# A change to a kernel

A Trainium2 kernel in raw Bass. Each change is traced through the code before it is run; then its result is given, and at the end why.

## The inputs

The reference program's inputs, by name, type and shape:

~~~text
x: float32 [50000, 96]
src: int32 [50000]
dst: int32 [50000]
edge_attr_32: float32 [50000, 32]
L0_gnn_W: float32 [96, 96]
L0_gnn_b: float32 [96]
L1_gnn_W1_msg: float32 [96, 96]
L1_gnn_W1_edge: float32 [32, 96]
L1_gnn_W1_root: float32 [96, 96]
L1_gnn_b1: float32 [96]
L1_gnn_W2_msg: float32 [96, 96]
L1_gnn_W2_edge: float32 [32, 96]
L1_gnn_W2_root: float32 [96, 96]
L1_gnn_b2: float32 [96]
L2_gnn_W: float32 [96, 96]
L2_gnn_b: float32 [96]
L3_gnn_W: float32 [96, 96]
L3_gnn_att_src: float32 [96]
L3_gnn_att_dst: float32 [96]
L3_gnn_bias: float32 [96]
~~~

## The kernel

This version passes the check below. Parts that the changes do not touch are left out, as marked.

~~~python
import numpy as np
import concourse.bass as bass
from concourse import mybir
from contextlib import ExitStack
F32 = mybir.dt.float32
I32 = mybir.dt.int32
F16 = mybir.dt.float16
ALU = mybir.AluOpType
ACT = mybir.ActivationFunctionType
D = 96
DE = 32
# ... lines 12 to 17 stand in the diff
EP = NP
NCH = (K + Q - 1) // Q
FIX = K
TR = EP + 128
YW = D + 2
COUNT, ROW = D, D + 1
# ... lines 24 to 29 stand in the diff
LEAK_ATT = 0.2
assert N_NODES == N_EDGES and (NCH - 1) * Q < K <= NCH * Q and K < 1 << BITS
class Kept:
    pass
class Stage(ExitStack):
    def __init__(self, nc):
        super().__init__()
        self.nc, self.sems = nc, []
    def sem(self, name):
        self.sems.append(self.enter_context(self.nc.semaphore(name)))
        return self.sems[-1]
def tiles(c):
    return min(Q, K - c * Q) if c < NCH else 1
def cols(c):
    first = c * Q if c < NCH else FIX
    return slice(first, first + tiles(c))
# ... lines 46 to 49 left out
STARTS = [b * Q for b in range(NCH - 1)] + [NCH * Q - 8, NCH * Q - 4, NCH * Q - 2, K, K + 1]
NL = len(STARTS) - 2
def width(c):
    return STARTS[c + 1] - STARTS[c]
def span(c):
    return slice(STARTS[c], STARTS[c + 1])
def part_of(table, c):
    if c < NL:
        return table[0:EP, :].rearrange("(p k) d -> p k d", p=128)[:, span(c), :]
    return table[EP:TR, :].rearrange("(p k) d -> p k d", k=1)
def place(G, c):
    slot, first = STARTS[c] // Q % G.shape[1], STARTS[c] % Q
    return G[:, slot, first:first + width(c), :]
# ... lines 63 to 75 stand in the diff
    return [step] if 0 <= step < NL else [NL] if step == NL + late else []
def kept_in(s, slots):
    return sum(STARTS[c] // Q % slots == s for c in range(NL))
def rounds(n, s, of):
    return (n - s + of - 1) // of
# ... lines 81 to 84 left out
    for first, last in zip(firsts, lasts):
# ... lines 86 to 102 left out
def norm_stats(dve, tile_of, n, st, mv, u, done):
# ... lines 104 to 108 left out
    last.then_inc(done, 1)
def norm_shift(dve, mv, rstd, shift, u, n, done):
    dve.scalar_tensor_tensor(shift[:, u, 0:n], mv[:, u, 0:n, 0], -1.0, rstd[:, u, 0:n],
                             ALU.mult, ALU.mult).then_inc(done, 1)
# ... lines 113 to 117 left out
def segment_kernel(nc, x, src_k, dst_ext, dst_before, starts, edge_k, W0, b0, W1m, W1e, W1r, b1, W2m, W2e, W2r, b2,
                   Wg, bg, Wa, att, ba, out):
    ctx = ExitStack()
    with ctx:
        def sb(name, shape, dt=F32):
            return ctx.enter_context(nc.sbuf_tensor(name, shape, dt))
        def sem(name):
            return ctx.enter_context(nc.semaphore(name))
        dram = lambda name, shape: nc.dram_tensor(name, shape, F32).ap()
        xs = dram("xs", (NP, YW))
        t1, r1 = dram("t1", (TR, D)), dram("r1", (TR, D))
        t2, r2 = dram("t2", (TR, D)), dram("r2", (TR, D))
        t3 = dram("t3", (TR, 2 * D))
# ... lines 131 to 136 stand in the diff
        k.ident = sb("ident", [128, 128])
        k.before = sb("before", [128, 128])
        k.iota_lo = sb("iota_lo", [128, KP], F16)
        k.iota_hi = sb("iota_hi", [128, 128], F16)
        k.pid = sb("pid", [128, 1])
# ... lines 142 to 144 left out
        k.src = sb("src", [128, K], I32)
        k.nidx = sb("nidx", [128, K + 1], I32)
        k.dstf = sb("dstf", [128, K])
        k.next_same = sb("next_same", [128, K])
        k.dead = sb("dead", [128, K])
# ... lines 150 to 152 left out
        k.carry_from = sb("carry_from", [128, 128])
        k.carry_into = sb("carry_into", [128, 128])
        k.through = sb("through", [D, 128])
# ... lines 156 to 167 stand in the diff
        layer1(nc, k, fourth, third, "b", t2, r2, h1b, edge_k, W2e, (t3,), None)
        k.own = sb("own", [128, K + 1, 2])
        third.close()
# ... lines 171 to 177 stand in the diff
        def sb(name, shape, dt=F32):
            return ctx.enter_context(nc.sbuf_tensor("nu_" + name, shape, dt))
        def ps(name):
            return ctx.enter_context(nc.psum_tensor("nu_" + name, [128, 512], F32))
        def sem(name):
            return stage.sem("nu_" + name)
# ... lines 184 to 192 left out
        lo = sb("lo", [128, K])
        t = sb("t", [128, K])
        ti = sb("ti", [128, K], I32)
# ... lines 196 to 199 left out
        hot_lo = sb("hot_lo", [128, 2, Q, KP], F16)
        hot_hi = sb("hot_hi", [128, 2, Q, 128], F16)
        half_all = sb("half_all", [128, 1])
        nid = sb("nid", [128, K])
        summed = sb("summed", [128, K])
        zero_nodes = sb("zero_nodes", [128, K])
# ... lines 206 to 211 stand in the diff
        consts = sem("consts")
        zeroed = sem("zeroed")
# ... lines 214 to 218 left out
        tallied = sem("tallied")
        padded = sem("padded")
        start_known = sem("start_known")
        row_sums = sem("row_sums")
        row_offs = sem("row_offs")
# ... lines 224 to 229 stand in the diff
        def _(sp):
            sp.dma_start(dcur[:, :], flat(1)).then_inc(k.dst_in, 16)
            sp.dma_start(dnext[:, :], flat(2)).then_inc(k.dst_in, 16)
# ... lines 233 to 241 stand in the diff
                      allow_small_or_imprecise_dtypes=True).then_inc(consts, 1)
            pool.iota(k.iota_hi[:, :], [[1, 128]], base=0, channel_multiplier=0,
# ... lines 244 to 246 left out
            pool.iota(k.pid[:, :], [[1, 1]], base=0, channel_multiplier=1,
# ... lines 248 to 251 left out
            pool.memset(k.ident[:, :], 0.0).then_inc(zeroed, 1)
            pool.wait_ge(zeroed, 2)
            pool.affine_select(out=k.before[:, :], in_=k.before[:, :], compare_op=ALU.is_gt, fill=0.0,
# ... lines 255 to 260 stand in the diff
            pool.indirect_dma_start(E[:, :], None, windows_of,
                                    bass.IndirectOffsetOnAxis(first_free[:, 0:1], 1)).then_inc(windows, 16)
        @block.vector
        def _(dve):
# ... lines 265 to 285 left out
            dve.tensor_scalar(from_lo[:, :], lo[:, :], -1.0, 0.5, ALU.mult, ALU.add).then_inc(keyed, 1)
# ... lines 287 to 309 left out
            for c in range(NCH):
                if c >= 2:
                    dve.wait_ge(tallied, c - 1)
# ... lines 313 to 323 left out
            dve.wait_ge(tallied, NCH)
# ... lines 325 to 345 left out
        def _(act):
            act.wait_ge(consts, 7)
            act.wait_ge(keyed, 1)
            for c in range(NCH):
                if c >= 2:
                    act.wait_ge(tallied, c - 1)
                for q in range(EXACT, tiles(c)):
                    made = act.activation(hot_lo[:, c % 2, q, :], k.iota_lo[:, :], ACT.Sign,
                                          bias=from_lo[:, c * Q + q:c * Q + q + 1])
                made.then_inc(upto_ready, 1)
        @block.tensor
        def _(pe):
# ... lines 358 to 360 left out
            for c in range(NCH):
# ... lines 362 to 366 left out
                for q in range(EXACT, tiles(c)):
                    done = pe.matmul(psU[:, 0:KP], hot_hi[:, c % 2, q, :], hot_lo[:, c % 2, q, :],
                                     start=c == 0 and q == EXACT, stop=c == NCH - 1 and q == tiles(c) - 1)
                done.then_inc(tallied, 1)
            pe.wait_ge(row_sums, 1)
            pe.matmul(psO[:, 1:2], k.before[:, :], summed[:, K - 1:K], start=True, stop=True).then_inc(row_offs, 1)
def entry(nc, k, stage, x, dst_before, starts, xs, b0):
    RING = 8
# ... lines 375 to 381 stand in the diff
            return ctx.enter_context(nc.sbuf_tensor("en_" + name, shape, dt))
        def ps(name, banks=1):
            return ctx.enter_context(nc.psum_tensor("en_" + name, [128, banks * 512], F32))
        def sem(name):
            return stage.sem("en_" + name)
        dprev = sb("dprev", [128, 1], I32)
        ends = sb("ends", [128, 2, 128], I32)
        f = sb("f", [128, K + 1])
        s_hi = sb("s_hi", [128, K])
        s_from = sb("s_from", [128, K])
        hi = sb("hi", [128, K + 1])
        lo = sb("lo", [128, K + 1])
# ... lines 394 to 416 stand in the diff
        consts = sem("consts")
        keyed = sem("keyed")
        s_signs = sem("s_signs")
        s_hot = sem("s_hot")
# ... lines 421 to 432 stand in the diff
        x_out = [sem(f"x_out{u}") for u in range(YRING)]
        placed = [k.sem(f"en_placed{s}") for s in range(RING)]
        block = ctx.enter_context(nc.Block())
        @block.sync
        def _(sp):
            sp.dma_start(dprev[:, :], dst_before).then_inc(loaded, 16)
            sp.dma_start(ends[:, 0, :], starts[0:1, :].to_broadcast([128, 128])).then_inc(loaded, 16)
            sp.dma_start(ends[:, 1, :], starts[1:2, :].to_broadcast([128, 128])).then_inc(loaded, 16)
            sp.dma_start(b0r[:, :], b0.to_broadcast([128, D])).then_inc(loaded, 16)
            def load(c):
                u = c % YRING
                if c >= YRING:
                    sp.wait_ge(x_out[u], 16 * (c // YRING))
                sp.dma_start(y[:, u, 0:tiles(c), 0:D], rows(x, c)).then_inc(x_in[u], 16)
            for c in range(YRING - 1):
                load(c)
            for c in range(NCH):
                sp.wait_ge(scaled, c + 1)
                sp.wait_ge(headed, c + 1)
                sp.dma_start(rows(xs, c), y[:, c % YRING, 0:tiles(c), :]).then_inc(x_out[c % YRING], 16)
                if c + YRING - 1 < NCH:
                    load(c + YRING - 1)
            for u in range(YRING):
                sp.wait_ge(x_out[u], 16 * rounds(NCH, u, YRING))
        @block.gpsimd
        def _(pool):
            pool.memset(after[:, :], 1.0).then_inc(consts, 1)
# ... lines 460 to 466 stand in the diff
                    pool.wait_ge(s_tallied, NHOT)
                    pool.wait_ge(tallied, NHOT + 1)
                for q in range(tiles(c)):
                    at = cols(c).start + q
                    pool.indirect_dma_start(k.O[:, at, :], None, x,
                                            bass.IndirectOffsetOnAxis(k.nidx[:, at:at + 1], 0))\
# ... lines 473 to 478 stand in the diff
            dve.drain()
# ... lines 480 to 485 stand in the diff
            dve.tensor_tensor(k.cont[:, 1:K], k.dstf[:, 1:K], k.dstf[:, 0:K - 1], ALU.is_equal)
            dve.memset(k.cont[:, 0:1], 0.0)
# ... lines 488 to 497 left out
            dve.tensor_tensor(k.dead[:, :], f[:, 0:K], t[:, 0:K], ALU.mult)
            dve.drain()
            dve.tensor_tensor(k.lastok[:, :], t[:, 0:K], k.dead[:, :], ALU.subtract)
            dve.scalar_tensor_tensor(hi[:, 0:K], k.dead[:, :], 1.0, k.iota_lo[:, 0:K], ALU.mult, ALU.mult,
                                     accum_out=dcol[:, :])
# ... lines 503 to 508 stand in the diff
            dve.drain()
            dve.scalar_tensor_tensor(hi[:, 0:K], hi[:, 0:K], 1.0, row[:, :], ALU.add, ALU.mult)
            dve.scalar_tensor_tensor(hi[:, FIX:FIX + 1], hi[:, FIX:FIX + 1], 1.0, k.has_dead[:, :],
# ... lines 512 to 515 left out
            for c in range(NHOT + 1):
                u, n = c % 2, hots(c)
                at = slice(hot_at(c), hot_at(c) + n)
                alike = lambda keys: (iota_hi.unsqueeze(1).to_broadcast([128, n, 128]),
                                      keys[:, at].unsqueeze(2).to_broadcast([128, n, 128]), ALU.is_equal)
                if c < NHOT:
                    if c >= 2:
                        dve.wait_ge(s_tallied, c - 1)
                    dve.tensor_tensor(hot_s_hi[:, u, 0:n, :], *alike(s_hi)).then_inc(s_hot, 1)
                if c >= 2:
# ... lines 526 to 566 stand in the diff
            dve.scalar_tensor_tensor(k.carry_into[:, :], ends[:, 1, :], k.dstf[:, 0:1], after[:, :],
                                     ALU.is_equal, ALU.mult)
            dve.memset(shifted[:, 0:1], 0.0)
            dve.tensor_tensor(shifted[:, 1:128], ends[0:D, 1, 0:127], ends[0:D, 0, 1:128], ALU.is_equal)
            dve.tensor_tensor(k.through[:, :], ends[0:D, 0, :], ends[0:D, 1, :], ALU.is_equal)
            dve.drain()
# ... lines 573 to 582 stand in the diff
            for c in range(NHOT + 1):
                u, n = c % 2, hots(c)
                if c < NHOT:
                    if c >= 2:
                        act.wait_ge(s_tallied, c - 1)
                    for q in range(n):
                        made = act.activation(hot_s_lo[:, u, q, :], k.iota_lo[:, :], ACT.Sign,
                                              bias=s_from[:, c * HOT + q:c * HOT + q + 1])
                    made.then_inc(s_signs, 1)
# ... lines 592 to 607 stand in the diff
                u, n = c % 2, hots(c)
# ... lines 609 to 628 stand in the diff
    with ctx:
        def sb(name, shape, dt=F32):
            return ctx.enter_context(nc.sbuf_tensor("l0_" + name, shape, dt))
        def ps(name, banks):
            return ctx.enter_context(nc.psum_tensor("l0_" + name, [128, banks * 512], F32))
# ... lines 634 to 639 stand in the diff
        inv = sb("inv", [128, 4, Q])
        st = sb("st", [128, Q, 6])
# ... lines 642 to 647 left out
        psS, psX, psN, psP = ps("psS", 1), ps("psX", 1), ps("psN", 2), ps("psP", 4)
        N = psN[:, :].rearrange("p (q d) -> p q d", q=Q)
# ... lines 650 to 656 stand in the diff
        chained = sem("chained")
        carried = sem("carried")
        counted = sem("counted")
        turned_s = sem("turned_s")
# ... lines 661 to 664 left out
        rooted = sem("rooted")
# ... lines 666 to 675 left out
        block = ctx.enter_context(nc.Block())
        @block.sync
        def _(sp):
            clear(sp, old.sems)
            sp.dma_start(w0[:, :], W0).then_inc(weights, 16)
# ... lines 681 to 687 stand in the diff
                c = t - 2
                if c >= 0:
                    u, n = c % 2, width(c)
                    sp.wait_ge(taken, c + 1)
                    sp.dma_start(part_of(t1, c), tr_out[:, u, 0:n, 0:D]).then_inc(stored[u], 16)
                    sp.dma_start(part_of(r1, c), tr_out[:, u, 0:n, D:2 * D]).then_inc(stored[u], 16)
            for u in range(2):
# ... lines 695 to 701 stand in the diff
                    pool.wait_ge(counted, c - SLOTS + 1)
                    pool.wait_ge(chained, c - SLOTS + 2)
                    pool.wait_ge(kept[s], 16 * (c // SLOTS))
                for q in range(width(c)):
                    at = STARTS[c] + q
                    pool.indirect_dma_start(tile(c)[:, q, :], None, xs,
                                            bass.IndirectOffsetOnAxis(k.src[:, at:at + 1], 0))\
                        .then_inc(gathered.of(c), 16)
            for s in range(SLOTS):
                pool.wait_ge(kept[s], 16 * kept_in(s, SLOTS))
            pool.indirect_dma_start(F[:, 0, :], None, hist, bass.IndirectOffsetOnAxis(k.hrow[:, 0:1], 0))\
                .then_inc(headed, 16)
        @block.vector
# ... lines 715 to 724 stand in the diff
                    if at:
                        before = S[:, q - 1, 0:ROW] if q else tile(c - 1)[:, width(c - 1) - 1, 0:ROW]
                        done = dve.scalar_tensor_tensor(S[:, q, 0:ROW], before, k.cont[:, at:at + 1],
                                                        S[:, q, 0:ROW], ALU.mult, ALU.add)
                        if q < width(c) - 1:
                            dve.drain()
                done.then_inc(chained, 1)
            def close():
                dve.wait_ge(carried, 1)
                dve.wait_ge(headed, 16)
# ... lines 735 to 740 stand in the diff
                if c < NL:
                    dve.tensor_tensor(v, v, k.lastok[:, span(c)], ALU.mult)
                    dve.drain()
                dve.wait_ge(mixed, c + 1)
                for q in range(n):
                    at = STARTS[c] + q
# ... lines 747 to 751 left out
            def factors(c):
                u, n = c % 2, width(c)
                dve.wait_ge(rooted, c + 1)
# ... lines 755 to 757 left out
            for t in range(LAST + 1):
                if t < NL:
                    chain(t)
                if 1 <= t < NL + 2:
                    join(t - 1)
# ... lines 763 to 768 stand in the diff
                act.wait_ge(chained, c + 1)
                if c >= 4:
                    act.wait_ge(joined, c - 3)
                act.activation(inv[:, c % 4, 0:width(c)], tile(c)[:, :, COUNT], ACT.Sqrt).then_inc(counted, 1)
            def root(c):
                u, n = c % 2, width(c)
                act.wait_ge(measured, c + 1)
                act.activation(rstd[:, u, 0:n], mv[:, u, 0:n, 1], ACT.Sqrt, bias=k.eps[:, :]).then_inc(rooted, 1)
# ... lines 777 to 780 left out
            def copy(c, i, psum, to, turned, multiplied, copied):
                part = parts(c)[i]
                lanes = slice(part[0] * 128, (part[-1] + 1) * 128)
                act.wait_ge(turned, fours(c) + i + 1)
                if c >= 2:
                    act.wait_ge(multiplied, c - 1)
                act.activation(to[0:D, c % 2, lanes], psum[0:D, 0:len(part) * 128], ACT.Copy).then_inc(copied, 1)
            def take(c):
# ... lines 789 to 798 left out
                else:
                    act.activation(tr_out[:, u, 0, :], P[:, 0, 0:2 * D], ACT.Copy).then_inc(taken, 1)
            act.wait_ge(ready, 1)
            for t in range(LAST + 1):
# ... lines 803 to 814 left out
                if t == NL + 1:
                    copy(NL, 0, psS, sT, turned_s, mixed, copied_s)
                    count(NL)
                    root(NL)
                    apply(NL)
# ... lines 820 to 826 stand in the diff
                    pe.wait_ge(copied, fours(c) + i)
                turn(pe, psum, lambda q: tile_of(part[q]), len(part), k.ident).then_inc(turned, 1)
            def turn_s(c, i):
                pe.wait_ge(chained, c + 1)
                turn_half(c, i, psS, lambda q: tile(c)[:, q, 0:D], copied_s, turned_s)
# ... lines 832 to 834 left out
            def mix(c):
                pe.wait_ge(copied_s, fours(c + 1))
# ... lines 837 to 841 left out
            def multiply(c):
                pe.wait_ge(copied_x, fours(c + 1))
# ... lines 844 to 865 left out
def layer1(nc, k, stage, old, name, table, root_rows, hist, edge_k, We, to, node):
    first = name == "a"
    SLOTS = 4
    HELD = 3
    ctx = ExitStack()
    with ctx:
        def sb(tag, shape, dt=F32):
            return ctx.enter_context(nc.sbuf_tensor(f"l1{name}_{tag}", shape, dt))
        def ps(tag, banks):
            return ctx.enter_context(nc.psum_tensor(f"l1{name}_{tag}", [128, banks * 512], F32))
        def sem(tag):
            return stage.sem(f"l1{name}_{tag}")
# ... lines 878 to 884 left out
        if first:
# ... lines 886 to 889 left out
            psT, psP = ps("psT", 2), ps("psP", 4)
# ... lines 891 to 902 left out
        weights = sem("weights")
        ready = sem("ready")
        gathered = Landed(k, f"l1{name}", SLOTS)
        kept = [sem(f"kept{s}") for s in range(SLOTS)]
# ... lines 907 to 912 left out
        chained = sem("chained")
# ... lines 914 to 918 left out
        if first:
            turned, copied, multiplied = sem("turned"), sem("copied"), sem("multiplied")
            taken_t, taken_r = sem("taken_t"), sem("taken_r")
        else:
            measured, rooted, factored, normed = sem("measured"), sem("rooted"), sem("factored"), sem("normed")
            relued, exped, weighted = sem("relued"), sem("exped"), sem("weighted")
        tile = lambda c: place(G, c) if c < NL else F[:, :, :]
        V = lambda c: E[STARTS[c] // Q % WAYS][:, STARTS[c] % Q:STARTS[c] % Q + width(c), 0:D]
        LAST = NL + 1
        block = ctx.enter_context(nc.Block())
        @block.sync
        def _(sp):
            clear(sp, old.sems)
            sp.dma_start(we[:, :], We).then_inc(weights, 16)
            if first:
                Wm, Wr, b = node
                sp.dma_start(w[0:D, 0:D], Wm).then_inc(weights, 16)
                sp.dma_start(w[0:D, D:2 * D], Wr).then_inc(weights, 16)
                sp.dma_start(w[D:D + 1, D:2 * D], b).then_inc(weights, 16)
            def load(c):
# ... lines 939 to 942 left out
                if c >= HELD:
                    sp.wait_ge(turned if first else joined, c - HELD + 1)
# ... lines 945 to 955 left out
            def keep(h):
                sp.wait_ge(chained, h + 1)
                sp.dma_start(part_of(hist, h), tile(h)).then_inc(kept[STARTS[h] // Q % SLOTS], 16)
# ... lines 959 to 991 left out
        def _(dve):
# ... lines 993 to 996 left out
            def chain(c):
                S = tile(c)
                by = S if first else V(c)
# ... lines 1000 to 1009 left out
                for q in range(width(c)):
                    at = STARTS[c] + q
                    if at:
                        before = S[:, q - 1, :] if q else tile(c - 1)[:, width(c - 1) - 1, :]
                        done = dve.scalar_tensor_tensor(S[:, q, :], before, k.restart[:, at:at + 1], by[:, q, :],
# ... lines 1015 to 1125 left out
        def _(pe):
            pe.wait_ge(weights, 64 if first else 16)
            pe.wait_ge(ready, 1)
            def edges(c):
# ... lines 1130 to 1136 left out
                for a in range(0, width(c), 4):
# ... lines 1138 to 1142 left out
                    for i in range(n):
                        part = edge[:, at // 4, (at % 4 + i) * 128:(at % 4 + i + 1) * 128]
# ... lines 1145 to 1174 left out
def layer2(nc, k, stage, old, table, hist, t4, Wg, bg, Wa, att, ba):
    SLOTS = 3
    W2 = 2 * D
    ctx = ExitStack()
    with ctx:
        def sb(name, shape, dt=F32):
            return ctx.enter_context(nc.sbuf_tensor("l2_" + name, shape, dt))
        def ps(name, banks):
            return ctx.enter_context(nc.psum_tensor("l2_" + name, [128, banks * 512], F32))
        def sem(name):
            return stage.sem("l2_" + name)
# ... lines 1186 to 1201 left out
        psT, psX, psN, psP = ps("psT", 2), ps("psX", 2), ps("psN", 2), ps("psP", 2)
# ... lines 1203 to 1210 left out
        weights = sem("weights")
# ... lines 1212 to 1214 left out
        gathered = Landed(k, "l2", SLOTS)
        kept = [sem(f"kept{s}") for s in range(SLOTS)]
        headed = k.sem("l2_headed")
        chained = sem("chained")
# ... lines 1219 to 1227 left out
        rooted = sem("rooted")
# ... lines 1229 to 1237 left out
        LATE = 0
        LAST = NL + LATE + 6
        block = ctx.enter_context(nc.Block())
# ... lines 1241 to 1276 left out
        def _(dve):
# ... lines 1278 to 1284 left out
            def chain(c):
                S = tile(c)
                dve.wait_ge(gathered.of(c), gathered.by(c))
                dve.drain()
                for q in range(width(c)):
                    at = STARTS[c] + q
                    if at:
                        before = S[:, q - 1, :] if q else tile(c - 1)[:, width(c - 1) - 1, :]
                        done = dve.scalar_tensor_tensor(S[:, q, :], before, k.cont[:, at:at + 1], S[:, q, :],
# ... lines 1294 to 1444 left out
def layer3(nc, k, stage, t4, hist, out):
    SLOTS = 4
# ... lines 1447 to 1449 left out
    with ctx:
        def sb(name, shape, dt=F32):
            return ctx.enter_context(nc.sbuf_tensor("l3_" + name, shape, dt))
        def ps(name):
            return ctx.enter_context(nc.psum_tensor("l3_" + name, [128, 512], F32))
        def sem(name):
            return stage.sem("l3_" + name)
# ... lines 1457 to 1485 left out
        gathered = Landed(k, "l3", SLOTS)
        kept = [sem(f"kept{s}") for s in range(SLOTS)]
# ... lines 1488 to 1492 left out
        scaled = sem("scaled")
        exped = sem("exped")
        chained = sem("chained")
# ... lines 1496 to 1499 left out
        turned = sem("turned")
# ... lines 1501 to 1508 left out
        rooted = sem("rooted")
# ... lines 1510 to 1514 left out
        block = ctx.enter_context(nc.Block())
# ... lines 1516 to 1562 left out
        def _(dve):
# ... lines 1564 to 1579 left out
            def score(c):
                u, at, n = c % 2, STARTS[c], width(c)
                S = tile(c)
# ... lines 1583 to 1607 left out
            def chain(c):
                S, u = tile(c), c % 2
                dve.wait_ge(scaled, c + 1)
                for q in range(width(c)):
                    if c or q:
                        before = S[:, q - 1, 0:W3] if q else tile(c - 1)[:, width(c - 1) - 1, 0:W3]
                        done = dve.scalar_tensor_tensor(S[:, q, 0:W3], before, ex[:, u, 0, q:q + 1], S[:, q, 0:W3],
# ... lines 1615 to 1756 left out
def kernel(**inputs):
# ... lines 1758 to 1761 left out
    def put(name, array):
        arrays[name] = np.ascontiguousarray(array)
        return nc.dram_tensor(name, arrays[name].shape, mybir.dt.from_np(arrays[name].dtype),
                              kind="ExternalInput").ap()
    src, dst = (np.concatenate([np.asarray(inputs[name]), np.full(EP - N_EDGES, N_NODES, np.int32)])
# ... lines 1767 to 1770 left out
    dst_ext = np.concatenate([np.full(1, -1, np.int32), dst, np.full(1, NP, np.int32)])
    starts = np.stack([dst.reshape(128, K)[:, 0], dst.reshape(128, K)[:, K - 1]])
    attr = np.concatenate([np.asarray(inputs["edge_attr_32"]), np.zeros((EP - N_EDGES, DE), np.float32)])
    weights = {}
# ... lines 1775 to 1778 left out
        weights[name] = a.reshape(1, D) if a.ndim == 1 else a
# ... lines 1780 to 1788 left out
~~~

## The check

Each version is built for the chip and then run in the instruction-level simulator with its race detector on. The run must end, and the outputs must be finite and agree with the reference within bounds. A version can fail by a data race, a semaphore race, a deadlock, NaN or inf, wrong values, a read of memory that it has not written, or a refusal by the build. The simulator fills memory that was never written with NaN and refuses most reads of bytes that still belong to an earlier tile. The race detector takes semaphore waits and drains, with what follows from them, as order. Queue order serves between TensorE's matmuls and transposes, except in the row-tile case below; on another engine it does not order a compute instruction's write after an earlier compute instruction's read, whatever the distance. It also counts as data races, when nothing orders them, two engines on one PSUM bank and 32-partition quadrant, reads included; two matmuls from different row tiles of one tiling mode into one bank and quadrant; and two Pool instructions in which different Q7 cores both read or both write the same 16 partitions, the cores being counted from each operand's start partition. A wait on an engine's compute instruction covers its earlier compute instructions. Most reads of SBUF or PSUM bytes last written under another tensor's name are refused, padding included.

## Change 1, to the kernel above

~~~diff
--- before.py
+++ after.py
@@ -12,6 +12,8 @@
 Q = 8
 N_NODES = 50000
 N_EDGES = 50000
+RAW = 8
+LATE = 43
 K = 391
 KP = K + K % 2
 NP = 128 * K
@@ -24,6 +26,7 @@
 BITS = 9
 BIG = 1.0e38
 FAR = 1 << 20
+WHOLE = 1.5 * (1 << 23)
 LN_EPS = 1e-5
 MSG_EPS = 1e-7
 LEAK = 0.01
@@ -63,13 +66,14 @@
 def fours(c):
     return sum((width(i) + 3) // 4 for i in range(c))
 class Landed:
-    def __init__(self, k, name, slots):
+    def __init__(self, k, name, slots, first=0):
+        self.first = first
         self.slots = [k.sem(f"{name}_gathered{s}") for s in range(slots)]
         self.late = [k.sem(f"{name}_late{c}") for c in range(NCH, NL)]
     def of(self, c):
         return self.slots[c % len(self.slots)] if c < NCH else self.late[c - NCH]
     def by(self, c):
-        return 16 * (c // len(self.slots) * Q + width(c)) if c < NCH else 16 * width(c)
+        return 16 * ((c - self.first) // len(self.slots) * Q + width(c)) if c < NCH else 16 * width(c)
 def entering(step):
     return range(NCH - 1, NL) if step == NCH - 1 else range(step, min(step + 1, NCH - 1))
 def due(step, late):
@@ -131,6 +135,7 @@
         t4 = dram("t4", (TR, D + 2))
         h0, h1, h2, h3 = (dram(f"h{i}", (EP, w)) for i, w in enumerate((YW, D, 2 * D, YW)))
         h1b = dram("h1b", (EP, D))
+        xraw = dram("xraw", (128 * RAW * Q, D))
         k = Kept()
         k.sem = sem
         first, second, third, fourth, fifth = (ctx.enter_context(Stage(nc)) for _ in range(5))
@@ -156,12 +161,13 @@
         k.has_dead = sb("has_dead", [128, 1])
         k.no_carry = sb("no_carry", [128, 1])
         k.hrow = sb("hrow", [128, 1], I32)
+        k.raw_factor = sb("raw_factor", [128, RAW * Q])
         k.dst_in = sem("dst_in")
         k.src_in = sem("src_in")
-        numbering(nc, k, first, src_k, dst_ext)
+        numbering(nc, k, first, src_k, dst_ext, x, xraw)
         k.O = sb("O", [128, K + 1, D])
         entry(nc, k, first, x, dst_before, starts, xs, b0)
-        layer0(nc, k, second, first, xs, h0, t1, r1, W0, W1m, W1r, b1)
+        layer0(nc, k, second, first, x, xraw, xs, h0, t1, r1, W0, b0, W1m, W1r, b1)
         first.close()
         layer1(nc, k, third, second, "a", t1, r1, h1, edge_k, W1e, (t2, r2), (W2m, W2r, b2))
         second.close()
@@ -171,7 +177,7 @@
         layer2(nc, k, fifth, fourth, t3, h2, t4, Wg, bg, Wa, att, ba)
         fourth.close()
         layer3(nc, k, fifth, t4, h3, out)
-def numbering(nc, k, stage, src_k, dst_ext):
+def numbering(nc, k, stage, src_k, dst_ext, x, xraw):
     EXACT = 3
     ctx = ExitStack()
     with ctx:
@@ -206,6 +212,7 @@
         fp = sb("fp", [128, 1])
         first_free = sb("first_free", [128, 1], I32)
         E = sb("E", [128, K])
+        raw = sb("raw", [128, RAW, Q, D])
         psC, psU, psO = ps("psC"), ps("psU"), ps("psO")
         table = nc.dram_tensor("nu_table", (NP + K, 1), F32).ap()
         windows_of = table[0:NP, :].rearrange("(p k) d -> p (k d)", p=128)
@@ -224,6 +231,9 @@
         listed = sem("listed")
         in_table = sem("in_table")
         windows = k.sem("nu_windows")
+        raw_in = [k.sem(f"nu_raw_in{h}") for h in range(2)]
+        raw_out = sem("raw_out")
+        raw_half = lambda h: range(h * RAW // 2, (h + 1) * RAW // 2)
         block = ctx.enter_context(nc.Block())
         flat = lambda at: dst_ext[at:at + EP].rearrange("(p j) -> p j", p=128)
         @block.sync
@@ -233,9 +243,14 @@
             sp.dma_start(k.src[:, :], src_k).then_inc(k.src_in, 16)
             sp.wait_ge(consts, 3)
             sp.dma_start(table[NP:NP + K, :].rearrange("(p k) d -> p (k d)", p=1), nid[0:1, :]).then_inc(padded, 16)
-            sp.wait_ge(k.src_in, 16)
+            raw_rows = xraw.rearrange("(p c q) d -> p c q d", p=128, q=Q)
+            for h in range(2):
+                part = slice(raw_half(h)[0], raw_half(h)[-1] + 1)
+                sp.wait_ge(raw_in[h], 16 * Q * len(raw_half(h)))
+                sp.dma_start(raw_rows[:, part, :, :], raw[:, part, :, :]).then_inc(raw_out, 16)
             sp.wait_ge(listed, 1)
             sp.dma_start(table[0:NP, :].rearrange("(p k) d -> p (k d)", p=128), zero_nodes[:, :]).then_inc(in_table, 16)
+            sp.wait_ge(raw_out, 32)
         @block.gpsimd
         def _(pool):
             pool.iota(k.iota_lo[:, :], [[1, KP]], base=0, channel_multiplier=0,
@@ -255,6 +270,14 @@
                                base=0, pattern=[[1, 128]], channel_multiplier=-1).then_inc(consts, 1)
             pool.affine_select(out=k.ident[:, :], in_=k.ident[:, :], compare_op=ALU.not_equal, fill=1.0,
                                base=0, pattern=[[-1, 128]], channel_multiplier=1).then_inc(consts, 1)
+            pool.wait_ge(k.src_in, 16)
+            for h in range(2):
+                for c in raw_half(h):
+                    for q in range(Q):
+                        at = c * Q + q
+                        pool.indirect_dma_start(raw[:, c, q, :], None, x,
+                                                bass.IndirectOffsetOnAxis(k.src[:, at:at + 1], 0))\
+                            .then_inc(raw_in[h], 16)
             pool.wait_ge(start_known, 1)
             pool.wait_ge(padded, 16)
             pool.wait_ge(in_table, 16)
@@ -375,7 +398,10 @@
     HOT = 4
     NHOT = (K + HOT - 1) // HOT
     YRING = 4
-    HELD_BACK = NCH - 7
+    HELD_BACK = 36
+    TILES = RAW * Q
+    GROUPS = TILES // HOT
+    LOOKS = 3
     ctx = ExitStack()
     with ctx:
         def sb(name, shape, dt=F32):
@@ -394,23 +420,32 @@
         t = sb("t", [128, K + 1])
         ti = sb("ti", [128, K + 1], I32)
         dcol = sb("dcol", [128, 1])
+        pid_1 = sb("pid_1", [128, 1])
         after = sb("after", [128, 128])
         shifted = sb("shifted", [D, 128])
         row = sb("row", [128, K])
         inv_out = sb("inv_out", [128, K])
         b0r = sb("b0r", [128, D])
+        ident_16 = sb("ident_16", [128, 128], F16)
+        s_lo = sb("s_lo", [128, TILES])
+        found = sb("found", [128, 2, TILES])
+        picked = sb("picked", [128, LOOKS, KP], F16)
+        table = sb("table", [128, 2, 2, KP], F16)
+        low_bits = sb("low_bits", [128, K], I32)
         y = sb("y", [128, YRING, Q, YW])
-        spare = k.O[:, HELD_BACK * Q:K, :].rearrange("p a b -> p (a b)")
+        spare = k.O[:, HELD_BACK * Q:LATE * Q, :].rearrange("p a b -> p (a b)")
+        turned_hi = k.O[:, LATE * Q:K, :].rearrange("p a b -> p (a b)")[:, 0:TILES * 64].bitcast(F16)
         halves = lambda at, n: spare[:, at // 2:(at + n) // 2].bitcast(F16)
         width = 2 * HOT * KP
         hots = lambda c: min(HOT, K - c * HOT) if c < NHOT else 1
         hot_at = lambda c: c * HOT if c < NHOT else FIX
         hot_s_lo = halves(0, width).rearrange("p (u q j) -> p u q j", u=2, q=HOT)
         hot_lo = halves(width, width).rearrange("p (u q j) -> p u q j", u=2, q=HOT)
-        hot_s_hi, hot_hi, hot_hi_p, hot_hi_k = (
+        hot_s_hi, hot_hi, hot_hi_p = (
             halves(2 * width + i * 2 * HOT * 128, 2 * HOT * 128).rearrange("p (u q j) -> p u q j", u=2, q=HOT)
-            for i in range(4))
-        psS, psA, psB, psI, psC = ps("psS"), ps("psA"), ps("psB"), ps("psI"), ps("psC")
+            for i in range(3))
+        psS, psA, psB, psI, psC, psT = ps("psS"), ps("psA"), ps("psB"), ps("psI"), ps("psC"), ps("psT")
+        psL = [ps("psL0"), ps("psL1")]
         iota_lo, iota_hi = psI[:, 0:KP // 2].bitcast(F16), psI[:, KP // 2:KP // 2 + 64].bitcast(F16)
         factor, b0p = psC[:, 0:K], psC[:, K:K + D]
         loaded = sem("loaded")
@@ -421,12 +456,18 @@
         s_tallied = sem("s_tallied")
         hot = sem("hot")
         weighted_p = sem("weighted_p")
-        weighted_k = sem("weighted_k")
+        weighted_lo = sem("weighted_lo")
         tallied = sem("tallied")
+        ident_ready = sem("ident_ready")
+        src_turned = sem("src_turned")
+        src_copied = sem("src_copied")
+        tabled = sem("tabled")
+        spread = sem("spread")
+        looked = sem("looked")
+        raw_rooted = sem("raw_rooted")
         floored = sem("floored")
         rooted = sem("rooted")
         placed_rows = sem("placed_rows")
-        copied_b = sem("copied_b")
         x_in = [sem(f"x_in{u}") for u in range(YRING)]
         scaled = sem("scaled")
         headed = sem("headed")
@@ -460,7 +501,7 @@
             pool.wait_ge(consts, 1)
             pool.affine_select(out=after[:, :], in_=after[:, :], compare_op=ALU.is_gt, fill=0.0,
                                base=0, pattern=[[-1, 128]], channel_multiplier=1).then_inc(consts, 1)
-            for c in range(NCH + 1):
+            for c in range(LATE):
                 if c >= RING:
                     pool.wait_ge(placed[c % RING], 128 * (c // RING))
                 if c == HELD_BACK:
@@ -473,6 +514,8 @@
                         .then_inc(placed[c % RING], 16)
         @block.vector
         def _(dve):
+            dve.tensor_copy(ident_16[:, :], k.ident[:, :]).then_inc(ident_ready, 1)
+            dve.memset(table[:, :, :, :], 0.0)
             dve.tensor_copy(psI[:, 0:KP // 2], k.iota_lo[:, :].bitcast(F32))
             dve.tensor_copy(psI[:, KP // 2:KP // 2 + 64], k.iota_hi[:, :].bitcast(F32))
             dve.tensor_copy(f[:, 0:K], k.src[:, :])
@@ -480,6 +523,7 @@
             split(dve, f[:, 0:K], s_hi[:, :], lo[:, 0:K], t[:, 0:K], ti[:, 0:K])
             dve.drain()
             dve.tensor_scalar(s_from[:, :], lo[:, 0:K], -1.0, 0.5, ALU.mult, ALU.add).then_inc(keyed, 1)
+            dve.tensor_copy(s_lo[:, :], lo[:, 0:TILES])
             dve.wait_ge(loaded, 64)
             dve.wait_ge(consts, 2)
             dve.tensor_tensor(k.no_carry[:, :], k.dstf[:, 0:1], dprev[:, :], ALU.is_equal)
@@ -503,6 +547,7 @@
             dve.scalar_tensor_tensor(lo[:, 0:K], k.dead[:, :], 1.0, k.dead[:, :], ALU.mult, ALU.mult,
                                      accum_out=k.has_dead[:, :])
             dve.tensor_scalar(row[:, :], k.dead[:, :], -1.0, 1.0, ALU.mult, ALU.add)
+            dve.tensor_scalar(pid_1[:, :], k.pid[:, :], 1.0, None, ALU.add)
             dve.tensor_copy(f[:, :], k.nidx[:, :])
             dve.drain()
             split(dve, f[:, :], hi[:, :], lo[:, :], t[:, :], ti[:, :])
@@ -526,41 +571,24 @@
                     dve.wait_ge(tallied, c - 1)
                 dve.tensor_tensor(hot_hi[:, u, 0:n, :], *alike(hi)).then_inc(hot, 1)
                 for q in range(n):
-                    dve.tensor_scalar(hot_lo[:, u, q, :], iota_lo, lo[:, at.start + q:at.start + q + 1],
-                                      None, ALU.is_equal)
-                dve.drain()
-                column = iota_lo if c < NHOT else k.pid
-                at = at if c < NHOT else slice(0, 1)
-                dve.tensor_tensor(hot_hi_k[:, u, 0:n, :], hot_hi[:, u, 0:n, :],
-                                  column[:, at].unsqueeze(2).to_broadcast([128, n, 128]), ALU.mult)\
-                   .then_inc(weighted_k, 1)
+                    weight = float(c * HOT + q + 1) if c < NHOT else pid_1[:, 0:1]
+                    made = dve.tensor_scalar(hot_lo[:, u, q, :], iota_lo, lo[:, at.start + q:at.start + q + 1],
+                                             weight, ALU.is_equal, ALU.mult)
+                made.then_inc(weighted_lo, 1)
+            def write_table(i, values):
+                dve.tensor_copy(ti[:, 0:K], values)
+                dve.drain()
+                dve.tensor_scalar(low_bits[:, :], ti[:, 0:K], 255, None, ALU.bitwise_and)
+                dve.drain()
+                dve.tensor_copy(table[:, i, 1, 0:K], low_bits[:, :])
+                dve.tensor_tensor(table[:, i, 0, 0:K], values, low_bits[:, :], ALU.subtract).then_inc(tabled, 1)
+            def look(n):
+                i, tile = n // TILES, n % TILES
+                dve.wait_ge(spread, n + 1)
+                dve.scalar_tensor_tensor(picked[:, n % LOOKS, 0:K], k.iota_lo[:, 0:K], s_lo[:, tile:tile + 1], psL[n % 2][:, 0:K],
+                                         ALU.is_equal, ALU.mult, accum_out=found[:, i, tile:tile + 1])\
+                   .then_inc(looked, 1)
             dve.memset(y[:, :, :, COUNT:COUNT + 1], 1.0)
-            dve.wait_ge(s_tallied, NHOT)
-            dve.tensor_copy(t[:, 0:K], psS[:, 0:K])
-            dve.drain()
-            dve.tensor_tensor(inv_out[:, 1:K], t[:, 1:K], t[:, 0:K - 1], ALU.subtract)
-            dve.tensor_tensor(inv_out[:, 0:1], t[:, 0:1], t[:, K - 1:K], ALU.add)
-            dve.drain()
-            dve.tensor_scalar(inv_out[:, :], inv_out[:, :], 0.5, 1.0, ALU.mult, ALU.max).then_inc(floored, 1)
-            dve.wait_ge(rooted, 1)
-            dve.reciprocal(factor, inv_out[:, :])
-            dve.tensor_copy(b0p, b0r[:, :])
-            dve.wait_ge(tallied, NHOT + 1)
-            dve.wait_ge(copied_b, 1)
-            dve.drain()
-            dve.scalar_tensor_tensor(row[:, :], psA[:, 0:K], float(K), row[:, :], ALU.mult, ALU.add)\
-               .then_inc(placed_rows, 1)
-            for c in range(NCH + 1):
-                if c < NCH:
-                    u = c % YRING
-                    dve.wait_ge(x_in[u], 16 * (c // YRING + 1))
-                    n = tiles(c)
-                    dve.tensor_tensor(y[:, u, 0:n, 0:D], y[:, u, 0:n, 0:D],
-                                      factor[:, cols(c)].unsqueeze(2).to_broadcast([128, n, D]),
-                                      ALU.mult).then_inc(scaled, 1)
-                dve.wait_ge(placed[c % RING], 128 * (c // RING) + 16 * tiles(c))
-                dve.tensor_tensor(k.O[:, cols(c), :], k.O[:, cols(c), :],
-                                  b0p.unsqueeze(1).to_broadcast([128, tiles(c), D]), ALU.add)
             dve.tensor_tensor(k.hrow[:, :], dcol[:, :], k.pid_k[:, :], ALU.add)
             dve.scalar_tensor_tensor(k.carry_from[:, :], ends[:, 0, :], k.dstf[:, K - 1:K], k.before[:, :],
                                      ALU.is_equal, ALU.mult)
@@ -573,10 +601,48 @@
             dve.tensor_tensor(k.through[:, :], k.through[:, :], shifted[:, :], ALU.mult)
             dve.drain()
             dve.tensor_scalar(k.through[:, :], k.through[:, :], -1.0, BIG, ALU.add, ALU.mult)
-            dve.tensor_scalar(t[:, FIX:FIX + 1], k.has_dead[:, :], -1.0, 1.0, ALU.mult, ALU.add)
-            dve.tensor_copy(t[:, 0:K], k.dead[:, :])
-            dve.drain()
-            dve.scalar_tensor_tensor(k.nidx[:, :], t[:, :], float(FAR), f[:, :], ALU.mult, ALU.add)
+            dve.wait_ge(s_tallied, NHOT)
+            dve.tensor_copy(t[:, 0:K], psS[:, 0:K])
+            dve.drain()
+            dve.tensor_tensor(inv_out[:, 1:K], t[:, 1:K], t[:, 0:K - 1], ALU.subtract)
+            dve.tensor_tensor(inv_out[:, 0:1], t[:, 0:1], t[:, K - 1:K], ALU.add)
+            dve.drain()
+            dve.tensor_scalar(s_hi[:, :], inv_out[:, :], 0.5, 1.0, ALU.mult, ALU.max).then_inc(floored, 1)
+            dve.drain()
+            write_table(0, s_hi[:, :])
+            dve.wait_ge(rooted, 1)
+            dve.reciprocal(factor, inv_out[:, :])
+            dve.tensor_copy(b0p, b0r[:, :])
+            dve.wait_ge(tallied, NHOT + 1)
+            dve.reciprocal(t[:, 0:K], psB[:, 0:K])
+            dve.drain()
+            dve.tensor_tensor(t[:, 0:K], t[:, 0:K], psA[:, 0:K], ALU.mult)
+            dve.drain()
+            dve.tensor_scalar(t[:, 0:K], t[:, 0:K], WHOLE, None, ALU.add)
+            dve.drain()
+            dve.tensor_scalar(t[:, 0:K], t[:, 0:K], -WHOLE, None, ALU.add)
+            dve.drain()
+            dve.tensor_scalar(t[:, 0:K], t[:, 0:K], float(K), -1.0, ALU.mult, ALU.add)
+            dve.drain()
+            dve.tensor_tensor(row[:, :], t[:, 0:K], psB[:, 0:K], ALU.add).then_inc(placed_rows, 1)
+            dve.drain()
+            write_table(1, row[:, :])
+            for c in range(NCH):
+                u, n = c % YRING, tiles(c)
+                dve.wait_ge(x_in[u], 16 * (c // YRING + 1))
+                dve.tensor_tensor(y[:, u, 0:n, 0:D], y[:, u, 0:n, 0:D],
+                                  factor[:, cols(c)].unsqueeze(2).to_broadcast([128, n, D]),
+                                  ALU.mult).then_inc(scaled, 1)
+                dve.drain()
+                for i in range(c * LOOKS, min((c + 1) * LOOKS, 2 * TILES)):
+                    look(i)
+                if c < LATE:
+                    dve.wait_ge(placed[c % RING], 128 * (c // RING) + 16 * tiles(c))
+                    dve.tensor_tensor(k.O[:, cols(c), :], k.O[:, cols(c), :],
+                                      b0p.unsqueeze(1).to_broadcast([128, tiles(c), D]), ALU.add)
+            dve.wait_ge(raw_rooted, 1)
+            dve.reciprocal(k.raw_factor[:, :], found[:, 0, :])
+            dve.tensor_copy(k.src[:, 0:TILES], found[:, 1, :])
         @block.scalar
         def _(act):
             act.wait_ge(keyed, 1)
@@ -592,16 +658,21 @@
                 act.wait_ge(hot, c + 1)
                 act.activation(hot_hi_p[:, u, 0:n, :], hot_hi[:, u, 0:n, :], ACT.Copy,
                                scale=k.pid[:, :] if c < NHOT else 128.0).then_inc(weighted_p, 1)
+                if c < GROUPS:
+                    act.wait_ge(src_turned, c + 1)
+                    act.activation(turned_hi[:, c * HOT * 128:(c + 1) * HOT * 128], psT[:, :], ACT.Copy)\
+                       .then_inc(src_copied, 1)
             act.wait_ge(floored, 1)
-            act.activation(inv_out[:, :], inv_out[:, :], ACT.Sqrt).then_inc(rooted, 1)
-            act.wait_ge(tallied, NHOT + 1)
-            act.activation(row[:, :], psB[:, 0:K], ACT.Copy).then_inc(copied_b, 1)
+            act.activation(inv_out[:, :], s_hi[:, :], ACT.Sqrt).then_inc(rooted, 1)
             act.wait_ge(placed_rows, 1)
             for c in range(NCH):
                 u = c % YRING
                 if c >= YRING:
                     act.wait_ge(x_out[u], 16 * (c // YRING))
                 act.activation(y[:, u, 0:tiles(c), ROW], row[:, cols(c)], ACT.Copy).then_inc(headed, 1)
+                if c == TILES // LOOKS + 4:
+                    act.wait_ge(looked, TILES)
+                    act.activation(found[:, 0, :], found[:, 0, :], ACT.Sqrt).then_inc(raw_rooted, 1)
         @block.tensor
         def _(pe):
             for c in range(NHOT + 1):
@@ -609,20 +680,40 @@
                 first, final = c == 0, c == NHOT
                 if c < NHOT:
                     pe.wait_ge(s_hot, c + 1)
+                    if c < GROUPS:
+                        if c == 0:
+                            pe.wait_ge(ident_ready, 1)
+                        else:
+                            pe.wait_ge(src_copied, c)
+                        for q in range(n):
+                            turned = pe.matmul(psT[:, q * 128:(q + 1) * 128], hot_s_hi[:, u, q, :], ident_16[:, :],
+                                               start=True, stop=True)
+                        turned.then_inc(src_turned, 1)
                     pe.wait_ge(s_signs, c + 1)
                     for q in range(n):
                         done = pe.matmul(psS[:, 0:KP], hot_s_hi[:, u, q, :], hot_s_lo[:, u, q, :],
                                          start=c + q == 0, stop=c * HOT + q == K - 1)
                     done.then_inc(s_tallied, 1)
                 pe.wait_ge(weighted_p, c + 1)
-                pe.wait_ge(weighted_k, c + 1)
+                pe.wait_ge(weighted_lo, c + 1)
                 for q in range(n):
                     pe.matmul(psA[:, 0:KP], hot_hi_p[:, u, q, :], hot_lo[:, u, q, :], start=first and q == 0, stop=final)
                 for q in range(n):
-                    done = pe.matmul(psB[:, 0:KP], hot_hi_k[:, u, q, :], hot_lo[:, u, q, :],
+                    done = pe.matmul(psB[:, 0:KP], hot_hi[:, u, q, :], hot_lo[:, u, q, :],
                                      start=first and q == 0, stop=final)
                 done.then_inc(tallied, 1)
-def layer0(nc, k, stage, old, xs, hist, t1, r1, W0, Wm, Wr, b):
+            pe.wait_ge(src_copied, GROUPS)
+            for i in range(2 * TILES):
+                if i % TILES == 0:
+                    pe.wait_ge(tabled, i // TILES + 1)
+                if i >= 2:
+                    pe.wait_ge(looked, i - 1)
+                tile = i % TILES
+                for part in range(2):
+                    done = pe.matmul(psL[i % 2][:, 0:KP], turned_hi[:, tile * 128:(tile + 1) * 128],
+                                     table[:, i // TILES, part, :], start=part == 0, stop=part == 1)
+                done.then_inc(spread, 1)
+def layer0(nc, k, stage, old, x, xraw, xs, hist, t1, r1, W0, b0, Wm, Wr, b):
     SLOTS = 4
     HALF = Q // 2
     ctx = ExitStack()
@@ -634,6 +725,8 @@
         def sem(name):
             return stage.sem("l0_" + name)
         w0 = sb("w0", [D, D])
+        b0r = sb("b0r", [128, D])
+        no_head = sb("no_head", [128, 1])
         w = sb("w", [D + 1, 2 * D])
         G = sb("G", [128, SLOTS, Q, YW])
         F = sb("F", [128, 1, YW])
@@ -650,7 +743,9 @@
         P = psP[:, :].rearrange("p (b d) -> p b d", b=4)
         sums = psN[:, 512:512 + ROW]
         weights = sem("weights")
-        gathered = Landed(k, "l0", SLOTS)
+        gathered = Landed(k, "l0", SLOTS, RAW)
+        raw_in = [sem(f"raw_in{s}") for s in range(SLOTS)]
+        placed = [k.sem(f"l0_placed{c}") for c in range(LATE, NCH + 1)]
         kept = [sem(f"kept{s}") for s in range(SLOTS)]
         headed = k.sem("l0_headed")
         ready = sem("ready")
@@ -681,7 +776,21 @@
             sp.dma_start(w[0:D, 0:D], Wm).then_inc(weights, 16)
             sp.dma_start(w[0:D, D:2 * D], Wr).then_inc(weights, 16)
             sp.dma_start(w[D:D + 1, D:2 * D], b).then_inc(weights, 16)
+            sp.dma_start(b0r[:, :], b0.to_broadcast([128, D])).then_inc(weights, 16)
+            raw_rows = xraw.rearrange("(p c q) d -> p c q d", p=128, q=Q)
+            def load_raw(c):
+                s = c % SLOTS
+                if c >= SLOTS:
+                    sp.wait_ge(turned_s, fours(c - SLOTS + 1))
+                    sp.wait_ge(counted, c - SLOTS + 1)
+                    sp.wait_ge(chained, c - SLOTS + 2)
+                    sp.wait_ge(kept[s], 16 * (c // SLOTS))
+                sp.dma_start(tile(c)[:, :, 0:D], raw_rows[:, c, :, :]).then_inc(raw_in[s], 16)
+            for c in range(SLOTS):
+                load_raw(c)
             for t in range(LAST + 1):
+                if t >= 2 and t + 2 < RAW:
+                    load_raw(t + 2)
                 for h in range(NCH, NL) if t == NCH else range(t, min(t + 1, NCH)):
                     sp.wait_ge(chained, h + 1)
                     sp.dma_start(part_of(hist, h), tile(h)).then_inc(kept[STARTS[h] // Q % SLOTS], 16)
@@ -695,7 +804,13 @@
                 sp.wait_ge(stored[u], 32 * rounds(NL + 1, u, 2))
         @block.gpsimd
         def _(pool):
-            for c in range(NL):
+            for c in range(LATE, NCH + 1):
+                for q in range(tiles(c)):
+                    at = cols(c).start + q
+                    pool.indirect_dma_start(k.O[:, at, :], None, x,
+                                            bass.IndirectOffsetOnAxis(k.nidx[:, at:at + 1], 0))\
+                        .then_inc(placed[c - LATE], 16)
+            for c in range(RAW, NL):
                 s = c % SLOTS
                 if SLOTS <= c < NCH:
                     pool.wait_ge(turned_s, fours(c - SLOTS + 1))
@@ -715,10 +830,17 @@
         def _(dve):
             dve.memset(w[D:D + 1, 0:D], 0.0)
             dve.memset(xT[D:D + 1, :, :], 1.0).then_inc(ready, 1)
+            dve.wait_ge(weights, 80)
             def chain(c):
-                dve.wait_ge(gathered.of(c), gathered.by(c))
                 S = tile(c)
-                dve.tensor_copy(k.src[:, span(c)], S[:, :, ROW])
+                if c < RAW:
+                    dve.wait_ge(raw_in[c % SLOTS], 16 * (c // SLOTS + 1))
+                    dve.memset(S[:, :, COUNT:COUNT + 1], 1.0)
+                    dve.tensor_tensor(S[:, :, 0:D], S[:, :, 0:D],
+                                      k.raw_factor[:, span(c)].unsqueeze(2).to_broadcast([128, Q, D]), ALU.mult)
+                else:
+                    dve.wait_ge(gathered.of(c), gathered.by(c))
+                    dve.tensor_copy(k.src[:, span(c)], S[:, :, ROW])
                 dve.drain()
                 for q in range(width(c)):
                     at = STARTS[c] + q
@@ -735,6 +857,11 @@
                 dve.tensor_tensor(F[:, 0, 0:ROW], F[:, 0, 0:ROW], sums, ALU.add).then_inc(chained, 1)
             def join(c):
                 u, n, v = c % 2, width(c), inv[:, c % 4, 0:width(c)]
+                block = STARTS[c] // Q if c < NL else NCH
+                if block >= LATE and (c == NL or STARTS[c] % Q == 0):
+                    dve.wait_ge(placed[block - LATE], 16 * tiles(block))
+                    dve.tensor_tensor(k.O[:, cols(block), :], k.O[:, cols(block), :],
+                                      b0r[:, :].unsqueeze(1).to_broadcast([128, tiles(block), D]), ALU.add)
                 dve.wait_ge(counted, c + 1)
                 dve.reciprocal(v, v)
                 dve.drain()
@@ -763,6 +890,10 @@
                     factors(t - 1)
                 if t == NL:
                     close()
+            dve.tensor_scalar(no_head[:, :], k.has_dead[:, :], -float(FAR), float(FAR), ALU.mult, ALU.add)
+            dve.scalar_tensor_tensor(k.nidx[:, 0:K], k.dead[:, :], float(FAR), k.nidx[:, 0:K], ALU.mult, ALU.add)
+            dve.drain()
+            dve.tensor_tensor(k.nidx[:, FIX:FIX + 1], no_head[:, :], k.nidx[:, FIX:FIX + 1], ALU.add)
         @block.scalar
         def _(act):
             def count(c):
@@ -820,7 +951,7 @@
         @block.tensor
         def _(pe):
             pe.wait_ge(ready, 1)
-            pe.wait_ge(weights, 64)
+            pe.wait_ge(weights, 80)
             def turn_half(c, i, psum, tile_of, copied, turned):
                 part = parts(c)[i]
                 if c + i:
~~~

### Trace

1. Hunks in order.
- Constants `RAW = 8`, `LATE = 43`, `WHOLE`; `Landed.by` counts from `first`.
- New `xraw`, `k.raw_factor`, and extra call arguments.
- numbering: Pool gathers 64 columns of `x` into `raw` (`raw_in`), and SP stores them to `xraw` (`raw_out`).
- entry buffers: `HELD_BACK = 36`; `spare` and `turned_hi` inside `k.O`; banks `psT`, `psL`; `table`, `found`, `picked`, `s_lo`, `low_bits`.
- entry Pool: gathers chunks 0..42 only.
- entry DVE: weighted `hot_lo`, `write_table`, `look`, row by division; the `k.nidx` masking is removed.
- entry ACT and PE: turning through `psT`, lookups through `psL`.
- layer0: `b0r`, `weights` 80, `load_raw`, late `k.O` gathers (`placed`), raw branch of `chain`, `k.nidx` masking at the end.

2. numbering. The dropped `sp.wait_ge(k.src_in, 16)` reappears on Pool before `k.src` is read. Each half has 4·8 = 32 gathers, so `raw_in[h]` reaches 512, equal to `16 * Q * 4`. SP ends on `raw_out` 32. Closed.

3. Space. entry's PSUM: psS, psA, psB, psI, psC, psT, psL0, psL1 make 8 banks, the count the Trainium skill, "PSUM — Partial Sum Buffer", gives. `spare` spans columns 288..343, 56·96 floats = 10752 halves; it needs 2·3136 + 3·1024 = 9344. `turned_hi` has 47·96 = 4512 floats and needs 4096. SBUF grows about 8 KiB in entry; some `k` tensors are left out, so no total can be formed.

4. Do gathers overwrite the aliases too early? Chunks 36..42 cover `spare` and follow `s_tallied` and `tallied` at `c == HELD_BACK`. Columns 344 onward are gathered only in layer0, after entry's block. `k.O` keeps one name throughout. No clash.

5. `psT`. PE trip c waits `src_copied` c and writes four matmuls, each with `start=True`, on disjoint columns with no accumulation. ACT waits `src_turned` c+1 before copying. Trip 0 waits `ident_ready`; trip 15 brings `src_copied` to 16 = GROUPS, the value PE waits for later. Is there a cycle? ACT issues `s_signs`, `weighted_p`, then the copy; PE turns before it waits for either. None.

6. The removed drain in the hot loop. DVE no longer reads `hot_hi`. Its rewrite at trip c follows `tallied` c−1, which follows PE's wait on `weighted_lo` c−1, and that covers the earlier write. PE's new read of `hot_hi` is covered by `weighted_lo` c+1. `s_lo` reads `lo`; the drain after the `k.dead` product stands before `lo` is rewritten. `pid_1` is drained before use.

7. Row arithmetic. psB holds column+1 and psA holds partition·(column+1); f16 weights up to 391 are exact. Ratio rounded by `WHOLE`, times K, minus 1, plus psB gives p·K + column. FIX gives 128·K + pid, inside TR. Can psB be 0, giving inf? Only for a node with no slot; the lines that build `k.nidx` are left out, so this stays open and is not relied on. Table high parts are multiples of 256 up to about 50176, exact in f16. Every step in the chain has a drain.

8. Lookups. PE step i waits `looked` i−1, which frees `psL[i % 2]` from look i−2; `look(n)` waits `spread` n+1. It has one PSUM tensor input. Trip c runs looks 3c..3c+2; trip 21 runs 63..65 and trip 42 runs 126, 127. `picked` slots repeat only across a drain. ACT at c = 25 waits `looked` 64; it has already raised `headed` to 26, so `x_in` for trip 21 arrives. The final copy from `found[:, 1, :]` follows the drains of trips 43..48. Ordered.

9. layer0 counts. Five DMAs bring `weights` to 80. `by(8)` = 128, `by(12)` = 256, `by(48)` = 16·(80+4); slot 0 receives gathers 8, 12, … only, so these agree. Pool at c = 8 waits `kept[0]` 32 (h = 0, 4) and `chained` 6, which follows DVE's wait on the raw load of chunk 4. `load_raw(4)` at t = 2 waits `kept[0]` 16, issued at t = 0; `load_raw(7)` runs at t = 5.

10. Late gathers. `join` adds `b0r` for blocks 43..48 (c = 48 starts at 384, 7 tiles, wait 112) and block 49 at c = NL = 51. A drain follows the reciprocal. All seven `placed` waits precede the final write of `k.nidx`, so the offset reads are finished. `no_head` is drained before its read.

11. Who writes each column of `G` for chunks 0..3? `G` is `[128, SLOTS, Q, YW]` with YW = 98, COUNT = 96, ROW = 97. Before the change the gather from `xs` (NP, YW) filled all 98 columns of each row. Now:
- `sp.dma_start(tile(c)[:, :, 0:D], raw_rows[:, c, :, :])` writes 0..95.
- `dve.memset(S[:, :, COUNT:COUNT + 1], 1.0)` writes 96.
- The chain writes `S[:, q, 0:ROW]`, that is 0..96.
- DVE's opening memsets touch `w` and `xT` only.
Column 97 has no writer until the gather of chunk 8.

12. Who reads it? At t = 0 SP waits `chained` 1 and issues `sp.dma_start(part_of(hist, h), tile(h))`. `hist` is `h0` of width YW, `part_of` keeps every column, and `place` returns `G[:, slot, first:first + width(c), :]`. layer0's `tile` lambda is left out, but `S[:, :, ROW]` shows that the tile includes column 97. So the store reads column 97 of slot 0 on every schedule.

13. What do those bytes hold? layer0's tensors are allocated after `k.O` once entry's context has closed, where entry's tensors lay. `G` comes after `w0`, `b0r`, `no_head` and `w`, about 1.5 KiB, and its four slots span 12544 bytes. entry's `ends` (1024 bytes), `f`, `s_hi`, `s_from`, `hi`, `lo` lay in that range and were written. The check refuses most reads of SBUF or PSUM bytes last written under another tensor's name, padding included.

14. Weighing. The waits, banks and counts of steps 2 to 10 close. The possible inf of step 7, the SBUF total and the semaphore count rest on unprinted lines. The read in step 12 is certain and comes at layer0's first `hist` store. The forecast is that the run stops there, on column ROW of `l0_G`, which still holds an earlier tensor's bytes.

Verdict before the run: it reads memory that it has not written, or goes out of bounds (chance of passing: 8 in 100).

### Result

The version read memory that it had not written, or went out of bounds.

~~~text
RuntimeError: Attempt to read data for sbuf tensor l0_G (id: 83) accessed memory that's potentially conflicting with
  - en_f (line 408, 
~~~

## Trying a fix

Steps 11 to 13 found this fault: `l0_G` in the message is the tensor whose column ROW (97) nothing writes in the raw chunks, and `en_f`, entry's `f` at line 408, is an earlier owner named in step 13. The message is cut after 408, so any further tensors are not shown.

~~~diff
--- before.py
+++ after.py
@@ -836,5 +836,5 @@
                 if c < RAW:
                     dve.wait_ge(raw_in[c % SLOTS], 16 * (c // SLOTS + 1))
-                    dve.memset(S[:, :, COUNT:COUNT + 1], 1.0)
+                    dve.memset(S[:, :, COUNT:YW], 1.0)
                     dve.tensor_tensor(S[:, :, 0:D], S[:, :, 0:D],
                                       k.raw_factor[:, span(c)].unsqueeze(2).to_broadcast([128, Q, D]), ALU.mult)
~~~

The memset now fills columns 96 and 97 before `chained` lets SP store the tile. For chunks 4 to 7 it follows `raw_in`, whose load waited for `kept`, so it cannot race the earlier store. Column 97 of `hist` reaches only `F[:, 0, ROW]`, which no printed line uses. No space or count changes. The remaining risk is a later fault that the first stop hid, such as the `psB` reciprocal or the late gathers. Chance of passing: 84 in 100.

The patched version passed the check.

The run confirms that the wider memset closes the stale read and that no second fault lay behind it in the simulator; the patched version was not run on a chip. The patch ends the refused read: column ROW is written after `raw_in` and before `chained`. By the printed lines no result depends on that column, so the patch only replaces stale filler with written filler and quiets the check. Line 408 in the message is the `nc.sbuf_tensor` line in entry's `sb` helper, not the line `f = sb("f", [128, K + 1])`, which is line 415; the name `en_f` is what points to `f`. It adds no wait, and it keeps the raw path and every overlap. It does not show that `psB` is nonzero for other inputs.

## Why change 1 failed

The rule comes from the check: most reads of SBUF or PSUM bytes last written under another tensor's name are refused, this `hist` store's read among them. In the passing kernel the gather from `xs` filled all 98 columns of every row of `G`, and that protected `sp.dma_start(part_of(hist, h), tile(h))`.

In the printed lines column 97 of the stored row returns only through `F`, where `close` adds `0:ROW`, and the raw branch skips the copy from `S[:, :, ROW]`. The stale value therefore likely changes no result, and the 1.0 is filler.

The trace in hindsight. The forecast was right. Steps 11 and 12 decided it by listing the writers of each column of `G` against the full-width `hist` store.

Step 13 is likely false in one name: "`ends` (1024 bytes) … lay in that range". If tensors are packed in order after `k.O`, `ends` spans about 4..1027 and `G` starts at about 384 + 384 + 4 + 768 = 1540, so `f`, at about 1028..2595, is the first tensor under `G`. That step rested on a guessed allocation order, and step 12 on the left-out `tile` lambda. Step 1's "64 columns of `x`" is also wrong as worded: Pool gathers whole rows of `x`, indexed by 64 columns of `k.src`; nothing later depends on it.

The trace named no second fault. The patched version differs only in the memset, so the doubts on a zero in `psB`, the SBUF total and the semaphore count did not fail the build or the simulator.

To carry over. When a full-row gather into a tile is replaced for some chunks by a narrower load plus memsets, list the writer of every column and compare the list with the widest reader, such as a DMA that stores the whole tile.
